# A change to a kernel

A Trainium2 kernel in raw Bass. Each change is traced through the code before it is run; then its result is given, and at the end why.

## The inputs

From the reference program:

~~~python
kernel_name = 'mk_decoder_preln_d1_seqx_r4_30eed7'
~~~

The reference program's inputs, by name, type and shape:

~~~text
x: float32 [8, 256, 256]
ctx_1024: float32 [8, 256, 256]
L0_attn_w1: float32 [256, 256]
L0_attn_w2: float32 [256, 256]
L0_attn_w3: float32 [256, 256]
L0_attn_conv_w: float32 [256, 1, 3]
L0_attn_conv_b: float32 [256]
L0_attn_A_w: float32 [512, 256]
L0_attn_A_b: float32 [512]
L0_attn_B_w: float32 [512, 256]
L0_attn_B_b: float32 [512]
L0_attn_C_w: float32 [256, 512]
L0_attn_C_b: float32 [256]
L0_attn_D_w: float32 [256, 256]
L0_attn_D_b: float32 [256]
L0_attn_dl_w: float32 [512, 256]
L0_attn_dl_b: float32 [512]
L0_xattn_WQ: float32 [256, 256]
L0_xattn_bQ: float32 [256]
L0_xattn_WK: float32 [256, 256]
L0_xattn_bK: float32 [256]
L0_xattn_WV: float32 [256, 256]
L0_xattn_bV: float32 [256]
L0_xattn_WO: float32 [256, 256]
L0_xattn_bO: float32 [256]
L0_ffn_router_w: float32 [8, 256]
L0_ffn_w1: float32 [8, 256, 1024]
L0_ffn_w2: float32 [8, 1024, 256]
~~~

## The kernel

This version passes the check below. Parts that the changes do not touch are left out, as marked.

~~~python
from contextlib import ExitStack
import concourse.bass as bass
from concourse import mybir
F32 = mybir.dt.float32
F32R = mybir.dt.float32r
BF16 = mybir.dt.bfloat16
F16 = mybir.dt.float16
U32 = mybir.dt.uint32
ALU = mybir.AluOpType
ACT = mybir.ActivationFunctionType
AX = mybir.AxisListType
P = 128
B, L, D = 8, 256, 256
N = B * L
DC = D // P
NT = N // P
BLK = 512
TPB = BLK // P
# ... lines 19 to 21 left out
HEADS, HD = 16, 16
SCALE = 1.0 / HD ** 0.5
E, K, FF = 8, 2, 1024
FC = FF // P
CAP = int(1.25 * N * K / E) + 1
ST = 6
SP_ = -(-CAP // (ST * 4)) * 4
# ... lines 29 to 33 left out
NEG = -1e30
VP = 2 * HD
MIX = {}
# ... lines 37 to 53 left out
    def sb(name, shape, dt=F32):
        return ctx.enter_context(nc.sbuf_tensor(f"{prefix}_{name}", shape, dt))
# ... lines 56 to 58 left out
def ge(eng, sem, value):
    if value > 0:
        eng.wait_ge(sem, value)
class Chain:
    def __init__(self, eng, sem):
        self.eng, self.sem, self.n = eng, sem, 0
    def step(self, ins):
        self.n += 1
        ins.then_inc(self.sem, 1)
    def settled(self):
        self.eng.wait_ge(self.sem, self.n)
def split_product(pe, out, parts, first=True, last=True):
    n = 0
    for (lh, ll), (rh, rl) in parts:
        for a, b in ((lh, rh), (lh, rl), (ll, rh)):
            mm = pe.matmul(out, a, b, start=first and n == 0, stop=last and n == 3 * len(parts) - 1)
            n += 1
    return mm
def variance_and_mean(dve, own, ve_sem, st, mom, ve, s):
# ... lines 78 to 81 left out
    own.step(dve.tensor_scalar(mom[:, 0, s], mom[:, 1, s], 0.5, None, ALU.mult))
    own.step(dve.scalar_tensor_tensor(mom[:, 2, s], mom[:, 2, s], 0.25, mom[:, 2, s], ALU.mult, ALU.mult))
    own.step(dve.tensor_scalar(mom[:, 3, s], mom[:, 3, s], 1.0 / D, EPS, ALU.mult, ALU.add))
    own.settled()
    dve.tensor_tensor(ve[:, s], mom[:, 2, s], mom[:, 3, s], ALU.add).then_inc(ve_sem, 1)
def constants(nc, ctx):
# ... lines 88 to 94 stand in the diff
    pool.memset(c["mhalf"][:, :], -0.5).then_inc(S["zero"], 1)
    pool.memset(c["ident"][:, :], 0.0).then_inc(S["zero"], 1)
    pool.wait_ge(S["zero"], 2)
    pool.affine_select(out=c["ident"][:, :], in_=c["ident"][:, :], compare_op=ALU.not_equal, fill=1.0, base=0,
                       pattern=[[-1, P]], channel_multiplier=1).then_inc(S["ident"], 1)
def other_constants(pool, S, c):
# ... lines 101 to 117 stand in the diff
HIGH_ORDER = ("w1", "dl_w", "A_w", "B_w", "D_w", "WQ", "w2")
LOW_VECTOR = ("w1", "dl_w", "A_w", "B_w", "D_w")
LOW_GPSIMD = ("WQ", "w2")
PAIRS = ("Q", "T", "D", "W1", "W2", "TC", "W3", "K", "V", "C", "TQ")
def mixer_and_projections(nc, sems, c, x_sb, bo, a, disp, qd, kd, vd):
    with ExitStack() as ctx:
        sb, pb = memory(ctx, nc, "m")
        S = sems["m"]
# ... lines 126 to 150 left out
        vf = sb("vf", [P, TPB, HEADS * VP])
        banks = [pb(f"bank{n}", [P, BLK]) for n in range(8)]
        def weights(name, k, m0, m):
            at, _, out = MIX[name]
            s = slice(at + k * out + m0, at + k * out + m0 + m)
            return wh[:, s], wl[:, s]
        def columns(name):
            at, kc, out = MIX[name]
# ... lines 159 to 172 left out
        def pair(i, name, n):
            return banks[4 + 2 * ((len(PAIRS) * i + PAIRS.index(name)) % 2) + n]
# ... lines 175 to 181 stand in the diff
            @block.sync
            def _(sp):
                def weight(name, sem):
                    at, kc, out = MIX[name]
                    src = a["L0_xattn_" + name] if name in ("WQ", "WK", "WV") else a["L0_attn_" + name]
                    sp.dma_start(stage[:, at:at + kc * out].rearrange("p (k o) -> p k o", k=kc),
                                 src.rearrange("(k p) o -> p k o", p=P)).then_inc(S[sem], 16)
# ... lines 189 to 193 left out
                def load_context(i):
                    ge(sp, S["cT"], DC * i)
                    sp.dma_start(cin[:, :, :], rows(a["ctx_1024"], i)).then_inc(S["c_in"], 16)
                def store(i, dst, sem, done):
                    sp.wait_ge(S[done], DC * (i + 1))
                    for e in range(2):
                        for n, part in enumerate((qkh, qkh, qkl) if dst is qd else (qkh, qkl, qkh)):
                            sp.dma_start(dst.rearrange("(k e s q) n -> e s q k n", k=DC, e=2, s=3)[e, n][:, :, i * BLK:(i + 1) * BLK],
                                         part[64 * e:64 * e + 64, :, :].bitcast(F32)).then_inc(S[sem], 16)
                def store_v(i):
                    sp.wait_ge(S["vf"], 2 * (i + 1))
                    sp.dma_start(vd[i * BLK:(i + 1) * BLK, :].rearrange("(t p) v -> p t v", p=P), vf[:, :, :]).then_inc(S["v_st"], 16)
                load_x(0)
                weight("w1", "in_w1")
                for dst, src in ((cw, a["L0_attn_conv_w"].rearrange("(k p) t -> p k t", p=P)), (cb, a["L0_attn_conv_b"])):
                    sp.dma_start(dst[:], src).then_inc(S["in_conv"], 16)
# ... lines 210 to 212 left out
                for dst, src in ((dlb, a["L0_attn_dl_b"]), (Ab, a["L0_attn_A_b"]), (Bb, a["L0_attn_B_b"]),
                                 (Cb, a["L0_attn_C_b"]), (Db, a["L0_attn_D_b"])):
                    sp.dma_start(dst[:], src).then_inc(S["in_bias"], 16)
# ... lines 216 to 225 left out
                for dst, src in ((bq, a["L0_xattn_bQ"]), (bk, a["L0_xattn_bK"]), (bv[:, 0:D], a["L0_xattn_bV"].to_broadcast([P, D])),
                                 (bv[:, D:2 * D], a["L0_xattn_bV"].to_broadcast([P, D])),
                                 (bo, a["L0_xattn_bO"].to_broadcast([P, D]))):
                    sp.dma_start(dst[:, :], src).then_inc(S["in_rest"], 16)
                for i in range(NBLK + 2):
# ... lines 231 to 237 left out
                    if i == 1:
                        sp.wait_ge(S["blank"], 1)
# ... lines 240 to 242 left out
                sp.wait_ge(S["q_st"], 96 * NBLK)
                sp.wait_ge(S["k_st"], 96 * NBLK)
                sp.wait_ge(S["v_st"], 16 * NBLK)
                sp.wait_ge(S["blanked"], 16 * E)
            @block.gpsimd
            def _(pool):
# ... lines 249 to 260 left out
                def low(name, out, src, high, high_sem, n, count):
                    pool.wait_ge(S[high_sem], count)
                    pool.tensor_tensor(out[:, n, :], src, high[:, n, :].bitcast(F32), ALU.subtract).then_inc(S[name], 1)
# ... lines 264 to 276 left out
                for i in range(NBLK + 2):
# ... lines 278 to 284 left out
                    if i == 0:
                        low_weights(("w2", "w3"))
                        power(3, ve1, rstd1, slice(2 * TPB, NT))
                        split_done(pool, "D_w")
# ... lines 289 to 295 stand in the diff
                    if now:
                        g_low(i, 1)
# ... lines 298 to 307 left out
            def _(act):
                def high_weights(names, sem):
                    first, last = columns(names[0]).start, columns(names[-1]).stop
                    act.wait_ge(S[sem[0]], sem[1])
                    act.activation(wh[:, first:last], stage[:, first:last], ACT.Copy).then_inc(S["wh"], 1)
                def normed(i):
                    act.wait_ge(S["off1"], 1 if i == 1 else 2)
                    ge(act, S["xT"], DC * i)
                    ge(act, S["qT"], DC * (i - 2))
                    for t in range(TPB):
                        n = TPB * i + t
                        act.activation(xn[:, t, :], tile(n), ACT.Identity, bias=off1[:, n:n + 1], scale=rstd1[:, n:n + 1])\
                            .then_inc(S["xn"], 1)
                def x_high(i):
                    for k in range(DC):
                        act.wait_ge(S["xT"], DC * i + k + 1)
                        ge(act, S["v"], 2 * (i - 1))
                        act.activation(xbh[:, k, :], pair(i - 1, "T", k)[:, :], ACT.Copy).then_inc(S["xh"], 1)
                def before_conv(i, m):
# ... lines 327 to 329 left out
                    src = pair(i - 1, "W1", m)[:, :]
                    act.activation(ypad[:, m, :, 1:L + 1], src.rearrange("p (b l) -> p b l", b=2), ACT.Copy)
                    act.activation(cv[:, m, :], src, ACT.Identity, bias=cb[:, m:m + 1], scale=cw[:, m, 1:2]).then_inc(S["tap"], 1)
# ... lines 333 to 336 left out
                def s_high(i, m):
# ... lines 338 to 340 left out
                    act.activation(sh[:, m, :], cv[:, m, :], ACT.Copy).then_inc(S["sh"], 1)
# ... lines 342 to 482 left out
            def _(pe):
                def turn(out, src, sem, each=None):
                    for k in range(DC):
                        for t in range(TPB):
                            if each and k == 0:
                                pe.wait_ge(S[each[0]], each[1] + t + 1)
                            mm = pe.transpose(out[k][:, t * P:(t + 1) * P], src[:, t, k * P:(k + 1) * P], c["ident"][:, :])
# ... lines 490 to 543 left out
                def w3(i):
# ... lines 545 to 548 left out
                    for n in range(2):
                        for j in range(2):
# ... lines 551 to 562 left out
                            mm = pe.matmul(out, *parts[-1], start=False, stop=True, skip_group_check=True)
# ... lines 564 to 571 left out
                def values(i):
                    ge(pe, S["x_out"], 2 * i)
                    pe.wait_ge(S["dx"], DC * (i + 1))
                    for n in range(2):
                        for j in range(2):
                            tok = slice((2 * n + j) * P, (2 * n + j + 1) * P)
                            mm = split_product(pe, pair(i, "V", n)[:, j * D:(j + 1) * D],
# ... lines 579 to 627 left out
            def _(dve):
# ... lines 629 to 685 left out
                    dve.scalar_tensor_tensor(e[:, n % 2, :], ring("A", m)[:, :], Ab[:, m:m + 1], e[:, n % 2, :],
                                             ALU.add, ALU.mult).then_inc(S["ring"], 1)
# ... lines 688 to 708 left out
                def summed(i, m):
# ... lines 710 to 714 left out
                    for b in range(2):
                        s = slice(b * L, (b + 1) * L)
                        src = pair(i, "C", m)[:, s]
# ... lines 718 to 723 left out
                def normed(i):
                    dve.wait_ge(S["rstd"], i + 4)
                    dve.wait_ge(S["xT"], DC * upto(i + 3))
                    for t in range(TPB):
                        n = TPB * i + t
                        dve.tensor_scalar(xn[:, t, :], tile(n), mom2[:, 0, n:n + 1], rstd2[:, n:n + 1],
                                          ALU.subtract, ALU.mult).then_inc(S["xn2"], 1)
# ... lines 731 to 738 left out
                def value(i, n):
# ... lines 740 to 743 left out
                    for s in range(2):
                        ins = dve.tensor_tensor(v_rows(n, s), v_heads(pair(i, "V", n), s), v_heads(bv, s), ALU.add)
# ... lines 746 to 753 left out
                dve.tensor_scalar(cw[:, :, :], cw[:, :, :], 0.5, None, ALU.mult).then_inc(S["half"], 1)
                dve.tensor_scalar(cb[:, :], cb[:, :], 0.5, None, ALU.mult).then_inc(S["half"], 1)
# ... lines 756 to 769 left out
                dve.tensor_tensor(CDb[:, :], Cb[:, :], Db[:, :], ALU.add).then_inc(S["half"], 1)
# ... lines 771 to 848 left out
def attention_route_experts(nc, sems, c, x_sb, bo, wo_w, router_w, qd, kd, vd, md, disp, w1, w2, out):
    W1 = DC * FF
    W2 = FC * D
    HU = 2 * FC
    TU = 2 * DC
    FG = E * FC
    TOK, E0, DW, WS = D, D + 1, D + 2, D + 3
    GR = 2 * B
    NS = 3 * GR
# ... lines 858 to 864 stand in the diff
        A, S, R, F = sems["a"], sems["w"], sems["r"], sems["f"]
        x3 = sb("x3", [P, NT, XW])
        rw, wo = sb("rw", [P, DC, E]), sb("wo", [P, DC, D])
        st, mom = sb("st", [P, TPB, 6]), sb("mom", [P, 4, TPB])
        ve, rstd, off = sb("ve", [P, TPB]), sb("rstd", [P, TPB]), sb("off", [P, TPB])
        xt = sb("xt", [P, DC, BLK])
        m8, i8 = sb("m8", [P, TPB, 8]), sb("i8", [P, TPB, 8], U32)
        ef, hot = sb("ef", [P, K, TPB]), sb("hot", [P, K, TPB, E])
        both = sb("both", [P, NT, E], BF16)
        tmp, rank = sb("tmp", [P, K, TPB, E]), sb("rank", [P, K, TPB])
# ... lines 875 to 877 left out
        one, wr = sb("one", [P, TPB]), sb("wr", [P, TPB])
# ... lines 879 to 882 left out
        with ExitStack() as early:
            sba, pba = memory(early, nc, "a")
# ... lines 885 to 895 stand in the diff
        rows = [sb(f"rows{n}", [SP_, ST, XW]) for n in range(2)]
        ws, wm, to = sb("ws", [SP_, 2, ST]), sb("wm", [SP_, ST]), sb("to", [SP_, 3, ST], U32)
        xh = [sb(f"xh{n}", [P, DC, SLOTS], F32R) for n in range(2)]
        xl = [sb(f"xl{n}", [P, DC, SLOTS], F32R) for n in range(2)]
        th, v = sb("th", [P, 2, HALF]), sb("v", [P, 4, HALF])
        hh, hl = sb("hh", [P, 3, SLOTS], F32R), sb("hl", [P, 3, SLOTS], F32R)
# ... lines 902 to 908 stand in the diff
            return m[:, :].rearrange("p (k f) -> p k f", k=DC)[:, :, f * P:(f + 1) * P]
        def w2_piece(m, f):
            return m[:, f * D:(f + 1) * D]
        def half(n):
            return slice(n * HALF, (n + 1) * HALF)
        def due(t, offset):
            i, r = divmod(t - offset, 12)
            return i if r == 0 and 0 <= i < NBLK else None
# ... lines 917 to 919 left out
        with nc.Block(no_gpsimd_drain=True) as block:
            @block.sync
            def _(sp):
                def lay(g):
                    b, k = divmod(g, 2)
                    ge(sp, A["st"], 3 * (g - ITEMS + 1))
                    for m, src in ((q3[g % ITEMS], qd), (k3[g % ITEMS], kd)):
                        rows = src.rearrange("(k e s r p) n -> k e (s r) p n", k=DC, e=2, s=3, r=HD)
                        for e in range(2):
# ... lines 929 to 936 stand in the diff
                        sp.dma_start(q3[g % ITEMS][at:at + 2, :, :].bitcast(F32),
                                     md.rearrange("(g n e p) t -> g e n p t", n=2, e=2, p=4)[g, e]).then_inc(A[f"m_in{g % 2}"], 16)
                def values(b):
                    ge(sp, A["pv"], 6 * (b - 1))
                    sp.dma_start(v32[b % 2][:, :, :], vd[b * L:(b + 1) * L, :].rearrange("(t p) v -> p t v", p=P))\
# ... lines 942 to 954 left out
                def store_base(i):
                    sp.wait_ge(S["base"], i + 1)
# ... lines 957 to 959 left out
                sp.wait_ge(A["minus"], 2 * ITEMS)
# ... lines 961 to 963 left out
                sp.dma_start(rw[:, :, :], router_w.rearrange("(k p) e -> p k e", p=P)).then_inc(S["rw"], 16)
                for h in range(2):
                    for j in range(4):
                        at = 2 * HD * j + HD * h
                        src = wo_w.rearrange("(k h j v) d -> h j v k d", k=DC, h=2, j=4)[h, j]
                        sp.dma_start(wo[at:at + HD, :, :], src).then_inc(S["rw"], 16)
# ... lines 970 to 992 left out
            def _(pool):
                def with_bias(i):
                    m = x_sb[:, i * TPB * D:(i + 1) * TPB * D].rearrange("p (t d) -> p t d", d=D)
                    pool.tensor_tensor(m, m, bo[:, :].unsqueeze(1).to_broadcast([P, TPB, D]), ALU.add).then_inc(S["xb"], 1)
# ... lines 997 to 999 left out
                def base(i):
                    pool.wait_ge(S["x3"], TPB * (i + 1))
                    m = x_sb[:, i * TPB * D:(i + 1) * TPB * D].rearrange("p (t d) -> p t d", d=D)
                    pool.tensor_tensor(m, m, x3[:, i * TPB:(i + 1) * TPB, 0:D], ALU.add).then_inc(S["base"], 1)
                def scatter(i, n):
                    t, k = divmod(n, K)
                    t += i * TPB
                    if n == 0:
                        pool.wait_ge(S["tok"], 1)
                        pool.wait_ge(R["si"], i + 1)
                        pool.wait_ge(R["wr"], 3 * (i + 1))
                    pool.indirect_dma_start(
                        out=disp, out_offset=bass.IndirectOffsetOnAxis(ap=si[:, k, t:t + 1], axis=0),
                        in_=x3[:, t, :], in_offset=None,
                        bounds_check=E * SLOTS - 1, oob_is_err=False).then_inc(R["sent"], 16)
                def low_w1(e, f):
                    pool.wait_ge(F["w1h"], FC * e + f + 1)
                    pool.tensor_tensor(w1_piece(w1l, f), w1_piece(s1[e % 2], f), w1_piece(w1h, f).bitcast(F32), ALU.subtract)\
                        .then_inc(F["w1l"], 1)
# ... lines 1019 to 1032 left out
                        out=out, out_offset=bass.IndirectOffsetOnAxis(ap=to[:, e % 3, t:t + 1], axis=0),
                        in_=y[e % 2][:, t, :], in_offset=None, bounds_check=N + SLOTS - 1, oob_is_err=True,
                        compute_op=ALU.add).then_inc(F["added"], 16)
# ... lines 1036 to 1046 stand in the diff
                    with_bias(i)
                for t in range(END):
                    if due(t, BOTH) is not None:
# ... lines 1050 to 1057 stand in the diff
                low(0)
                for e in range(E):
                    for f in range(FC):
                        g = FC * e + f
# ... lines 1062 to 1067 left out
                for t in range(ST):
                    give(E - 1, t)
                pool.wait_ge(F["added"], 16 * ST * E)
            @block.scalar
            def _(act):
                def exps(n):
# ... lines 1074 to 1086 stand in the diff
                    act.wait_ge(S["xT"], 2 * i + j + 1)
                    ge(act, S["lg"], i)
                    act.activation(xt[:, :, j * L:(j + 1) * L], bank0[:, :].rearrange("p (k t) -> p k t", k=DC), ACT.Copy)\
                        .then_inc(S["xt"], 1)
                def ratio(i):
                    act.wait_ge(R["d"], i + 1)
                    ge(act, R["wr"], 3 * i)
                    act.activation(ex[:, :], d[:, :], ACT.Exp).then_inc(R["ex"], 1)
                def high_w1(e, f):
                    act.wait_ge(F[f"s1_{e % 2}"], 16 * (e // 2 + 1))
                    ge(act, F["h"], HU * (e - 1) + 2 * f + 2)
                    act.activation(w1_piece(w1h, f), w1_piece(s1[e % 2], f), ACT.Copy).then_inc(F["w1h"], 1)
                def turned(e, n):
                    f, k = divmod(n, DC)
                    act.wait_ge(F["T"], TU * e + n + 1)
                    ge(act, F["h"], HU * (e - 1))
                    act.activation(xh[e % 2][:, k, half(f)], tb[n % 2][:, 0:HALF], ACT.Copy).then_inc(F["xh"], 1)
# ... lines 1104 to 1107 left out
                def high(n):
# ... lines 1109 to 1111 left out
                    act.activation(hh[:, g % 3, half(u)], v[:, n % 4, :], ACT.Copy).then_inc(F["hh"], 1)
                def result(e, t):
                    if t < 2:
                        act.wait_ge(F["y"], 2 * e + 1)
                    else:
                        act.wait_ge(F["r"], FC * (e + 1))
                    act.wait_ge(F["ws"], e + 1)
# ... lines 1119 to 1140 stand in the diff
                    silu(n)
                for n in (0, 1):
                    high(n)
                for e in range(E):
                    for f in range(FC):
                        g = FC * e + f
# ... lines 1147 to 1151 left out
                        if e + 1 < E:
                            high_w1(e + 1, f)
                            if f in (3, 4):
                                turned(e + 1, 2 * (f - 3))
                                turned(e + 1, 2 * (f - 3) + 1)
                    for t in (0, 1, 4, 5):
                        result(e, t)
            @block.tensor
# ... lines 1160 to 1175 stand in the diff
                        pe.wait_ge(A[f"laid{g % ITEMS}"], LAID * (g // ITEMS + 1))
                    q, kx = q3[g % ITEMS], k3[g % ITEMS]
                    todo = [(p, e) for p in (range(4) if s == 0 else (2 * s - 2, 2 * s - 1)) for e in range(2)]
                    for n, (p, e) in enumerate(todo):
                        rows, keys = slice(64 * e, 64 * e + 3 * HD), P if s == 0 else L
                        tok = slice(0, P) if s == 0 else slice(P, L)
                        at = e * 4 * P + (p if s == 0 else p % 2) * keys
                        mm = pe.matmul(sbank[:, at:at + keys], q[rows, p, tok], kx[rows, p, 0:keys], start=False,
# ... lines 1184 to 1198 stand in the diff
                        pe.wait_ge(A[f"m_in{g % 2}"], 32 * (g // 2 + 1))
                    q, kx = q3[g % ITEMS], k3[g % ITEMS]
                    for p, e in heads(g, s):
                        rows = slice(64 * e, 64 * e + 3 * HD + 2)
                        tok = slice(P, L) if s == 2 else slice(0, L)
                        key = slice(P, L) if s == 2 else slice(0, P)
                        w = P if s == 2 else L
                        at = e * 4 * P + (p if s == 2 else p % 2) * w
                        mm = pe.matmul(tbank[:, at:at + w], kx[rows, p, key], q[rows, p, tok], start=False, stop=True,
                                       skip_group_check=True)
                    mm.then_inc(A["st"], 1)
                def weigh(n):
                    g, s = divmod(n, 3)
                    b, k = divmod(g, 2)
                    pe.wait_ge(A["exp"], n + 1)
# ... lines 1214 to 1245 stand in the diff
                    pe.wait_ge(A["o"], 2 * b + 2)
                    if b % 2 == 0:
# ... lines 1248 to 1250 left out
                    for t in range(2):
                        for k in range(DC):
                            at = (b % 2) * L + t * P
                            mm = pe.matmul(bank0[:, t * D:(t + 1) * D], ot[:, k, at:at + P], wo[:, k, :],
                                           start=k == 0, stop=k == DC - 1)
                    mm.then_inc(S["y"], 1)
                def x3_turn(i, j):
# ... lines 1258 to 1262 left out
                    for k in range(DC):
                        for t in range(2):
                            mm = pe.transpose(bank0[:, k * L + t * P:k * L + (t + 1) * P],
                                              x3[:, TPB * i + 2 * j + t, k * P:(k + 1) * P], c["ident"][:, :])
# ... lines 1267 to 1273 stand in the diff
                        for k in range(DC):
                            mm = pe.matmul(lb[:, t * E:(t + 1) * E], xt[:, k, t * P:(t + 1) * P], rw[:, k, :],
                                           start=k == 0, stop=k == DC - 1)
# ... lines 1277 to 1283 stand in the diff
                        t0 = max(n + 1 - TPB * i, 0)
                        pe.matmul(own[:, t0:TPB, :], c["onesb"][:, :],
                                  both[:, n, :].unsqueeze(1).to_broadcast([P, TPB - t0, E]),
                                  start=n == 0, stop=False, skip_group_check=True)
                    pe.matmul(own, c["before"][:, :], both[:, TPB * i:TPB * (i + 1), :], start=False, stop=True,
                              skip_group_check=True).then_inc(R["rb"], 1)
                def turn(e, n):
# ... lines 1291 to 1294 left out
                    for t in range(3):
                        mm = pe.transpose(tb[n % 2][:, t * SP_:(t + 1) * SP_], rows[e % 2][:, 3 * f + t, k * P:(k + 1) * P],
                                          c["ident"][0:SP_, 0:SP_])
                    mm.then_inc(F["T"], 1)
# ... lines 1299 to 1311 left out
                def result(g):
# ... lines 1313 to 1316 left out
                    for t in range(ST):
# ... lines 1318 to 1323 left out
                        for a, b in ((hh, w2h), (hh, w2l), (hl, w2h)):
                            mm = pe.matmul(eb[t // 2][0:SP_, (t % 2) * D:(t % 2 + 1) * D], a[:, g % 3, s], w2_piece(b, f),
                                           start=f == 0 and t % 2 == 0 and n == 0, stop=f == FC - 1 and n == 2,
                                           skip_group_check=True)
                            n += 1
                        if f == FC - 1 and t in (1, 3):
                            mm.then_inc(F["y"], 1)
                    mm.then_inc(F["r"], 1)
                for t in range(-LEAD, END):
                    u = t + LEAD
                    if batch_due(t) is not None:
                        project(batch_due(t))
                    for j in range(2):
                        if due(t, TURN + j) is not None:
                            x3_turn(due(t, TURN + j), j)
                    if due(t, LOGITS) is not None:
                        logits(due(t, LOGITS))
                    if due(t, RANKS) is not None:
                        ranks(due(t, RANKS))
                    if 0 <= t < NS:
                        turned_mask(t)
                    if u < NS:
                        mask(u)
                    if 0 <= t < NS:
# ... lines 1348 to 1355 stand in the diff
                    turn(0, n)
                hidden(0)
                for e in range(E):
                    for f in range(FC):
                        g = FC * e + f
# ... lines 1361 to 1367 left out
            def _(dve):
                own = Chain(dve, R["step"])
                step, settled = own.step, own.settled
                def maxima(u):
# ... lines 1372 to 1394 stand in the diff
                    dve.wait_ge(S["y"], b + 1)
                    m = x_sb[:, 2 * b * D:(2 * b + 2) * D]
# ... lines 1397 to 1403 left out
                def offset(i):
                    dve.wait_ge(S["rstd"], i + 1)
                    dve.scalar_tensor_tensor(off[:, :], mom[:, 0, :], -1.0, rstd[:, :], ALU.mult, ALU.mult).then_inc(S["off"], 1)
                def choose(i):
# ... lines 1408 to 1412 left out
                    for t in range(TPB):
                        dve.max_index(i8[:, t, :], m8[:, t, :], lb[:, t * E:(t + 1) * E]).then_inc(R["i8"], 1)
                    ge(dve, R["ex"], i)
                    dve.tensor_tensor(d[:, :], m8[:, :, 1], m8[:, :, 0], ALU.subtract).then_inc(R["d"], 1)
                    dve.wait_ge(R["i8"], TPB * (i + 1))
# ... lines 1418 to 1423 left out
                    dve.tensor_tensor(both[:, mine, :], hot[:, 0, :, :], hot[:, 1, :, :], ALU.add).then_inc(R["both"], 1)
                    dve.tensor_copy(x3[:, mine, E0], ef[:, 0, :]).then_inc(R["wr"], 1)
                    dve.wait_ge(R["ex"], i + 1)
# ... lines 1427 to 1430 left out
                    dve.tensor_tensor(x3[:, mine, WS], ex[:, :], wr[:, :], ALU.mult).then_inc(R["wr"], 1)
                    dve.wait_ge(R["wr"], 3 * i + 2)
                    dve.tensor_tensor(x3[:, mine, DW], wr[:, :], x3[:, mine, WS], ALU.subtract).then_inc(R["wr"], 1)
                def place(i):
                    mine = slice(TPB * i, TPB * (i + 1))
                    dve.wait_ge(R["rb"], i + 1)
                    counts = rb.rearrange("p (t e) -> p t e", t=TPB)
                    dve.tensor_tensor(tmp[:, :, :, :], counts.unsqueeze(1).to_broadcast([P, K, TPB, E]), hot[:, :, :, :],
                                      ALU.mult).then_inc(R["tmp"], 1)
                    dve.wait_ge(R["tmp"], i + 1)
                    step(dve.tensor_reduce(rank[:, :, :], tmp[:, :, :, :], AX.X, ALU.add))
                    settled()
                    step(dve.tensor_scalar(far[:, :, :], rank[:, :, :], float(CAP), float(FAR), ALU.is_ge, ALU.mult))
                    step(dve.scalar_tensor_tensor(at_[:, :, :], ef[:, :, :], float(SLOTS), rank[:, :, :], ALU.mult, ALU.add))
                    settled()
                    dve.tensor_tensor(si[:, :, mine], at_[:, :, :], far[:, :, :], ALU.add).then_inc(R["si"], 1)
                def split_w2(e, f):
                    dve.wait_ge(F[f"s2_{e % 2}"], 16 * (e // 2 + 1))
                    ge(dve, F["r"], FC * (e - 1) + f + 1)
                    step(dve.tensor_copy(w2_piece(w2h, f), w2_piece(s2[e % 2], f)))
                    settled()
                    dve.tensor_tensor(w2_piece(w2l, f), w2_piece(s2[e % 2], f), w2_piece(w2h, f).bitcast(F32), ALU.subtract)\
                        .then_inc(F["w2l"], 1)
# ... lines 1454 to 1462 left out
                def turned(e, n):
                    f, k = divmod(n, DC)
                    dve.wait_ge(F["xh"], TU * e + n + 1)
                    dve.tensor_tensor(xl[e % 2][:, k, half(f)], tb[n % 2][:, 0:HALF], xh[e % 2][:, k, half(f)].bitcast(F32),
                                      ALU.subtract).then_inc(F["xl"], 1)
                def gate(n):
# ... lines 1469 to 1472 left out
                    dve.scalar_tensor_tensor(v[:, n % 4, :], th[:, n % 2, :], 1.0, hb[n % 3][:, 0:HALF],
                                             ALU.add, ALU.mult).then_inc(F["v"], 1)
# ... lines 1475 to 1479 left out
                def result(e, t):
                    dve.wait_ge(F["y"], 2 * e + 2)
                    ge(dve, F["added"], 16 * ST * (e - 1))
                    dve.tensor_scalar(y[e % 2][:, t, :], eb[1][0:SP_, (t % 2) * D:(t % 2 + 1) * D], ws[:, e % 2, t:t + 1], None, ALU.mult)\
                        .then_inc(F["y_dve"], 1)
                for t in range(-LEAD, END):
# ... lines 1486 to 1493 stand in the diff
                        x2(batch_due(t))
                    if due(t, NORM) is not None:
# ... lines 1496 to 1505 stand in the diff
                gate(0)
                gate(1)
                low(0)
                for e in range(E):
                    for f in range(FC):
                        g = FC * e + f
# ... lines 1512 to 1526 left out
def build(nc, a, out):
    with ExitStack() as ctx:
        sems = {phase: Sems(ctx, nc, phase) for phase in "mawrf"}
        sb, _ = memory(ctx, nc, "g")
# ... lines 1531 to 1534 left out
        md = nc.dram_tensor("md", (2 * B * K * 8, L), F32).ap()
# ... lines 1536 to 1539 left out
        attention_route_experts(nc, sems, c, x_sb, bo, a["L0_xattn_WO"], a["L0_ffn_router_w"], qd, kd, vd, md, disp,
# ... lines 1541 to 1577 left out
~~~

## The check

Each version is built for the chip and then run in the instruction-level simulator with its race detector on. The run must end, and the outputs must be finite and agree with the reference within bounds. A version can fail by a data race, a semaphore race, a deadlock, NaN or inf, wrong values, a read of memory that it has not written, or a refusal by the build. The simulator fills memory that was never written with NaN and refuses most reads of bytes that still belong to an earlier tile.

## Change 1, to the kernel above

~~~diff
--- before.py
+++ after.py
@@ -88,7 +88,7 @@
     sb, _ = memory(ctx, nc, "c")
     return {
         "ident": sb("ident", [P, P]), "identb": sb("identb", [P, P], BF16), "identr": sb("identr", [P, P], F32R),
-        "mask": sb("mask", [P, P], BF16), "before": sb("before", [P, P], BF16), "onesb": sb("onesb", [P, P], BF16),
+        "mask": sb("mask", [P, P], BF16), "maskt": sb("maskt", [P, P], BF16), "before": sb("before", [P, P], BF16), "onesb": sb("onesb", [P, P], BF16),
         "blank": sb("blank", [SP_, ST, XW]), "mhalf": sb("mhalf", [P, NT]), "iota": sb("iota", [P, E]),
     }
 def first_constants(pool, S, c):
@@ -101,17 +101,20 @@
     pool.memset(c["blank"][:, :, :], 0.0).then_inc(S["zero"], 1)
     pool.memset(c["identb"][:, :], 0.0).then_inc(S["zero"], 1)
     pool.memset(c["mask"][:, :], 0.0).then_inc(S["zero"], 1)
+    pool.memset(c["maskt"][:, :], 0.0).then_inc(S["zero"], 1)
     pool.memset(c["onesb"][:, :], 1.0).then_inc(S["zero"], 1)
     pool.memset(c["before"][:, :], 1.0).then_inc(S["zero"], 1)
     for e in range(E):
         pool.memset(c["iota"][:, e:e + 1], float(e)).then_inc(S["zero"], 1)
-    pool.wait_ge(S["zero"], 7 + E)
+    pool.wait_ge(S["zero"], 8 + E)
     pool.iota(c["blank"][:, :, D:D + 1].bitcast(U32), [[1, ST], [1, 1]], base=N, channel_multiplier=ST)\
         .then_inc(S["blank"], 1)
     pool.affine_select(out=c["identb"][:, :], in_=c["identb"][:, :], compare_op=ALU.not_equal, fill=1.0, base=0,
                        pattern=[[-1, P]], channel_multiplier=1).then_inc(S["constant"], 1)
     pool.affine_select(out=c["mask"][:, :], in_=c["mask"][:, :], compare_op=ALU.is_ge, fill=NEG,
                        base=0, pattern=[[-1, P]], channel_multiplier=1).then_inc(S["constant"], 1)
+    pool.affine_select(out=c["maskt"][:, :], in_=c["maskt"][:, :], compare_op=ALU.is_ge, fill=NEG,
+                       base=0, pattern=[[1, P]], channel_multiplier=-1).then_inc(S["constant"], 1)
     pool.affine_select(out=c["before"][:, :], in_=c["before"][:, :], compare_op=ALU.is_ge,
                        fill=0.0, base=-1, pattern=[[1, P]], channel_multiplier=-1).then_inc(S["constant"], 1)
 RING = {"dl": (0, 2, 5, 8), "A": (1, 3, 6, 9), "B": (4, 7, 10, 11)}
@@ -175,7 +178,7 @@
         def upto(i):
             return min(i, NBLK)
         def v_rows(n, s):
-            return vf[:, 2 * n:2 * n + 2, :].rearrange("p t (k j q v) -> p (t k) j q v", k=DC, j=4, q=4)[:, :, :, 3 * s, :]
+            return vf[:, 2 * n:2 * n + 2, :].rearrange("p t (k j q v) -> p (t k) j q v", k=DC, j=4, q=4)[:, :, :, 2 * s, :]
         def v_heads(m, s):
             return m[:, :].rearrange("p (k s j v) -> p k s j v", s=2, j=4, v=HD)[:, :, s, :, :]
         with nc.Block() as block:
@@ -289,7 +292,7 @@
                     if now:
                         g_low(i, 0)
                     if i == 0:
-                        pool.memset(vf[:, :, :], 0.0).then_inc(S["vzero"], 1)
+                        pool.memset(vf[:, :, :], 1.0).then_inc(S["vzero"], 1)
                     if last and now:
                         z_low(i - 1, 0)
                         z_low(i - 1, 1)
@@ -858,7 +861,7 @@
     LEAD = 7
     ITEMS = 4
     LAID = 16 * 4
-    PROJECT, BOTH, NORM, TURN, LOGITS, RANKS, SEND = 8, 14, 16, 17, 21, 24, 25
+    PROJECT, BOTH, NORM, TURN, LOGITS, RANKS, SEND = 8, 14, 16, 19, 22, 24, 26
     END = 12 * (NBLK - 1) + SEND + TPB * K
     with ExitStack() as ctx:
         sb, pb = memory(ctx, nc, "w")
@@ -885,11 +888,12 @@
             q3 = [sba(f"q3_{n}", [P, 4, L], F32R) for n in range(ITEMS)]
             k3 = [sba(f"k3_{n}", [P, 4, L], F32R) for n in range(ITEMS)]
             v32 = [sba(f"v32_{n}", [P, 2, HEADS * VP]) for n in range(2)]
-            ones = sba("ones", [P, 2, VP])
-            nm = [sba(f"nm{n}", [P, 2, 2, 4]) for n in range(2)]
-            mt = [sba(f"mt{n}", [8, 2, L], F32R) for n in range(2)]
+            nm = [sba(f"nm{n}", [P, 2, 4, 2]) for n in range(2)]
+            mx = sba("mx", [P, 2, 2 * 8], F32R)
+            mt = [sba(f"mt{n}", [P, 32]) for n in range(2)]
             pr = [sba(f"pr{n}", [P, 8 * P]) for n in range(3)]
-            rc, ot = sba("rc", [P, L]), sba("ot", [P, DC, BLK])
+            po, rc = sba("po", [P, 2, DC * 4, VP]), sba("rc", [P, 2, DC * 4])
+            on, ot = sba("on", [P, L]), sba("ot", [P, DC, BLK])
             sbank, tbank = pba("scores", [P, 8 * P]), pba("turned", [P, 8 * P])
             obank = [pba(f"out{n}", [P, 4 * P]) for n in range(2)]
             bank0, bank1 = pba("shared0", [P, 4 * P]), pba("shared1", [P, 4 * P])
@@ -902,7 +906,7 @@
         y = [sb(f"y{n}", [SP_, ST, D]) for n in range(2)]
         b0, b1, b2, b3, b4, b5, b6, b7 = [pb(f"bank{n}", [P, 512]) for n in range(8)]
         tb, hb, eb = (b0, b1), (b2, b3, b7), (b4, b5, b6)
-        mt_bank, lb, rb = bank1[0:8, 0:L], bank1[:, L:L + TPB * E], bank1[:, L + TPB * E:L + 2 * TPB * E]
+        lb, rb = bank1[:, L:L + TPB * E], bank1[:, L + TPB * E:L + 2 * TPB * E]
         def tile(m, n):
             return m[:, n * D:(n + 1) * D]
         def w1_piece(m, f):
@@ -929,8 +933,8 @@
                             sp.dma_start(m[64 * e:64 * e + 3 * HD, :, :].bitcast(F32), rows[k, e][:, :, b * L:(b + 1) * L])\
                                 .then_inc(A[f"laid{g % ITEMS}"], 16)
                 def maxima(g):
-                    sp.wait_ge(A["ml"], g + 1)
-                    sp.dma_start(md.rearrange("(g n h) t -> g h n t", n=2, h=8)[g], mt[g % 2][:, :, :].bitcast(F32)).then_inc(A["md"], 16)
+                    sp.wait_ge(A["mx"], g + 1)
+                    sp.dma_start(md.rearrange("(g c) (t j q) -> g j (c t) q", c=16, t=2, q=32)[g], mt[g % 2][:, :]).then_inc(A["md"], 16)
                     sp.wait_ge(A["md"], 16 * (g + 1))
                     for e in range(2):
                         at = 64 * e + 3 * HD
@@ -1036,11 +1040,6 @@
                 for m in k3:
                     for e in range(2):
                         pool.memset(m[64 * e + 32:64 * e + 64, :, :].bitcast(F32), -1.0).then_inc(A["minus"], 1)
-                pool.wait_ge(A["minus"], 2 * ITEMS)
-                pool.memset(ones[:, :, :], 0.0).then_inc(A["ones"], 1)
-                pool.wait_ge(A["ones"], 1)
-                for n in range(2):
-                    pool.memset(ones[:, n, n * HD:(n + 1) * HD], 1.0).then_inc(A["ones"], 1)
                 pool.iota(x3[:, :, TOK:TOK + 1].bitcast(U32), [[P, NT], [1, 1]], base=0, channel_multiplier=1)\
                     .then_inc(S["tok"], 1)
                 for i in range(NBLK):
@@ -1050,8 +1049,8 @@
                         power(due(t, BOTH))
                     if due(t, TURN) is not None:
                         base(due(t, TURN))
-                    if t % 4 == 2 and t // 4 < FC:
-                        low_w1(0, t // 4)
+                    if t % 6 == 3 and t // 6 < FC:
+                        low_w1(0, t // 6)
                     for n in range(TPB * K):
                         if due(t, SEND + n) is not None:
                             scatter(due(t, SEND + n), n)
@@ -1074,13 +1073,9 @@
                     act.wait_ge(A["st"], n + 1)
                     ge(act, A["pv"], n - 2)
                     act.activation(pr[n % 3][:, :], tbank[:, :], ACT.Exp, scale=SCALE).then_inc(A["exp"], 1)
-                def maxima_high(g):
-                    act.wait_ge(A["mT"], g + 1)
-                    ge(act, A["md"], 16 * (g - 1))
-                    act.activation(mt[g % 2][:, 0, :], mt_bank, ACT.Copy).then_inc(A["mh"], 1)
-                def normed(i):
+                def normed(i, j):
                     act.wait_ge(S["off"], i + 1)
-                    for t in range(TPB):
+                    for t in (2 * j, 2 * j + 1):
                         act.activation(x3[:, TPB * i + t, 0:D], tile(x_sb, TPB * i + t), ACT.Identity,
                                        bias=off[:, t:t + 1], scale=rstd[:, t:t + 1]).then_inc(S["x3"], 1)
                 def x3_copy(i, j):
@@ -1119,22 +1114,19 @@
                     ge(act, F["added"], 16 * ST * (e - 1))
                     act.activation(y[e % 2][:, t, :], eb[t // 2][0:SP_, (t % 2) * D:(t % 2 + 1) * D], ACT.Copy,
                                    scale=ws[:, e % 2, t:t + 1]).then_inc(F["y_act"], 1)
-                maxima_high(0)
-                maxima_high(1)
                 for t in range(END):
                     if t < NS:
                         exps(t)
-                    if t % 3 == 2 and (t + 4) // 3 < GR:
-                        maxima_high((t + 4) // 3)
-                    if due(t, NORM) is not None:
-                        normed(due(t, NORM))
+                    for j in range(2):
+                        if due(t, NORM + 1 + j) is not None:
+                            normed(due(t, NORM + 1 + j), j)
                     for j in range(2):
                         if due(t, TURN + j) is not None:
                             x3_copy(due(t, TURN + j), j)
                     if due(t, LOGITS) is not None:
                         ratio(due(t, LOGITS))
-                    if t % 4 == 2 and t // 4 < FC:
-                        high_w1(0, t // 4)
+                    if t % 6 == 3 and t // 6 < FC:
+                        high_w1(0, t // 6)
                 for n in range(TU):
                     turned(0, n)
                 for n in (0, 1):
@@ -1160,16 +1152,19 @@
             def _(pe):
                 def heads(g, s):
                     return [(p, e) for p in range(4) for e in range(2) if s == 2 or p // 2 == s]
+                def corners(bank, start, m, stationary):
+                    for n, (e, r) in enumerate(((0, 0), (1, 1), (0, 1), (1, 0))):
+                        half = slice(64 * r, 64 * r + 64)
+                        out = bank[:, e * 4 * P:(e + 1) * 4 * P].rearrange("q (p k) -> q p k", p=m)
+                        pe.matmul(out[:, :, start + 64 * r:start + 64 * r + 64], stationary[half, :],
+                                  c["identb"][half, half].unsqueeze(1).to_broadcast([64, m, 64]),
+                                  start=n < 2, stop=False, skip_group_check=True)
                 def mask(u):
-                    s = u % 3
                     ge(pe, A["nm"], u)
-                    for e in range(2):
-                        bank = sbank[:, e * 4 * P:(e + 1) * 4 * P]
-                        out = bank.rearrange("q (p k) -> q p k", p=4) if s == 0 else \
-                            bank.rearrange("q (p k) -> q p k", p=2)[:, :, P:2 * P]
-                        n = 4 if s == 0 else 2
-                        pe.matmul(out, c["identb"][:, :], c["mask"][:, :].unsqueeze(1).to_broadcast([P, n, P]),
-                                  start=True, stop=False, skip_group_check=True)
+                    if u % 3 == 0:
+                        corners(sbank, 0, 4, c["maskt"])
+                    else:
+                        corners(sbank, P, 2, c["maskt"])
                 def scores(u):
                     g, s = divmod(u, 3)
                     if s == 0:
@@ -1184,15 +1179,8 @@
                                        stop=True, skip_group_check=True)
                     mm.then_inc(A["s"], 1)
                 def turned_mask(n):
-                    s = n % 3
                     ge(pe, A["exp"], n)
-                    for e in range(2):
-                        bank = tbank[:, e * 4 * P:(e + 1) * 4 * P]
-                        out = bank.rearrange("k (p q) -> k p q", p=4) if s == 2 else \
-                            bank.rearrange("k (p q) -> k p q", p=2)[:, :, 0:P]
-                        m = 4 if s == 2 else 2
-                        pe.matmul(out, c["mask"][:, :], c["identb"][:, :].unsqueeze(1).to_broadcast([P, m, P]),
-                                  start=True, stop=False, skip_group_check=True)
+                    corners(tbank, 0, 4 if n % 3 == 2 else 2, c["mask"])
                 def turned(n):
                     g, s = divmod(n, 3)
                     if s == 0:
@@ -1214,32 +1202,17 @@
                     if s == 0:
                         ge(pe, A["o"], g - 1)
                         pe.wait_ge(A[f"v_in{b % 2}"], 16 * (b // 2 + 1))
-                        if g == 0:
-                            pe.wait_ge(A["ones"], 3)
                     t, w = (1, P) if s == 2 else (0, L)
                     for h in ((0, 1) if s == 2 else (s,)):
-                        for part in range(2):
-                            for j in range(4):
-                                jj, e = divmod(j, 2)
-                                p = 2 * h + jj
-                                at = e * 4 * P + (p if s == 2 else p % 2) * w
-                                head = 8 * k + 2 * j + h
-                                lhs = ones[:, h, :] if part else v32[b % 2][:, t, head * VP:(head + 1) * VP]
-                                mm = pe.matmul(obank[g % 2][32 * j:32 * j + 32, part * L + L - w:part * L + L], lhs,
-                                               pr[n % 3][:, at:at + w], start=s == 0 and part == 0, stop=True,
-                                               skip_group_check=True)
+                        for j in range(4):
+                            jj, e = divmod(j, 2)
+                            p = 2 * h + jj
+                            at = e * 4 * P + (p if s == 2 else p % 2) * w
+                            head = 8 * k + 2 * j + h
+                            mm = pe.matmul(obank[g % 2][32 * j:32 * j + 32, (h + 1) * L - w:(h + 1) * L],
+                                           v32[b % 2][:, t, head * VP:(head + 1) * VP], pr[n % 3][:, at:at + w],
+                                           start=s == 0, stop=True, skip_group_check=True)
                     mm.then_inc(A["pv"], 1)
-                def turn_maxima(g):
-                    pe.wait_ge(A["nm"], 3 * g + 3)
-                    ge(pe, A["ml"], g)
-                    i = (3 * g - 4 - LOGITS) // 12
-                    ge(pe, R["i8"], TPB * (i + 1))
-                    i = (3 * g - 4 - RANKS) // 12
-                    ge(pe, R["tmp"], i + 1)
-                    for q in range(2):
-                        mm = pe.matmul(mt_bank[:, q * P:(q + 1) * P], nm[g % 2][:, q, :, :].rearrange("p e h -> p (e h)"),
-                                       c["ident"][:, :], start=True, stop=True)
-                    mm.then_inc(A["mT"], 1)
                 def project(b):
                     if b == 0:
                         pe.wait_ge(S["rw"], 16 * 9)
@@ -1267,7 +1240,6 @@
                     mm.then_inc(S["xT"], 1)
                 def logits(i):
                     pe.wait_ge(S["xt"], 2 * (i + 1))
-                    pe.wait_ge(A["ml"], min(4 * i + 9, GR))
                     ge(pe, R["i8"], TPB * i)
                     ge(pe, R["tmp"], i)
                     for t in range(TPB):
@@ -1277,7 +1249,6 @@
                     mm.then_inc(S["lg"], 1)
                 def ranks(i):
                     pe.wait_ge(R["both"], i + 1)
-                    pe.wait_ge(A["ml"], min(4 * i + 10, GR))
                     ge(pe, R["tmp"], i)
                     own = rb.rearrange("p (t e) -> p t e", t=TPB)
                     for n in range(TPB * (i + 1) - 1):
@@ -1348,8 +1319,6 @@
                         turned(t)
                     if u < NS:
                         scores(u)
-                    if t % 3 == 2 and 0 <= (t + 4) // 3 < GR:
-                        turn_maxima((t + 4) // 3)
                     if 1 <= t <= NS:
                         weigh(t - 1)
                 for n in range(TU):
@@ -1372,23 +1341,32 @@
                     g, s = divmod(u, 3)
                     dve.wait_ge(A["s"], u + 1)
                     if s == 0:
-                        ge(dve, A["mT"], g - 1)
-                        src, dst = sbank[:, :].rearrange("q (h k) -> q h k", h=8), nm[g % 2][:, 0, :, :].rearrange("q e h -> q (e h)")
+                        src, dst = sbank[:, :].rearrange("q (e p k) -> q e p k", e=2, p=4), nm[g % 2][:, :, :, 0]
                     else:
-                        src = sbank[:, :].rearrange("q (e p k) -> q e p k", e=2, p=2)
-                        dst = nm[g % 2][:, 1, :, 2 * s - 2:2 * s]
+                        src, dst = sbank[:, :].rearrange("q (e p k) -> q e p k", e=2, p=2), nm[g % 2][:, :, 2 * s - 2:2 * s, 1]
                     dve.tensor_reduce(dst, src, AX.X, ALU.max).then_inc(A["nm"], 1)
-                def maxima_low(g):
-                    dve.wait_ge(A["mh"], g + 1)
-                    dve.tensor_tensor(mt[g % 2][:, 1, :], mt_bank, mt[g % 2][:, 0, :].bitcast(F32), ALU.subtract).then_inc(A["ml"], 1)
+                def turn_maxima(g):
+                    dve.wait_ge(A["nm"], 3 * g + 3)
+                    ge(dve, A["mx"], g)
+                    flat = nm[g % 2][:, :, :, :].rearrange("q e p t -> q (e p t)")
+                    step(dve.tensor_copy(mx[:, 0, :], flat))
+                    settled()
+                    step(dve.tensor_tensor(mx[:, 1, :], flat, mx[:, 0, :].bitcast(F32), ALU.subtract))
+                    settled()
+                    ge(dve, A["md"], 16 * (g - 1))
+                    dve.transpose(mt[g % 2][:, :], mx[:, :, :].rearrange("q n c -> q (n c)").bitcast(F32)).then_inc(A["mx"], 1)
                 def divide(g):
                     b, k = divmod(g, 2)
                     dve.wait_ge(A["pv"], 3 * g + 3)
-                    step(dve.reciprocal(rc[:, :], obank[g % 2][:, L:2 * L]))
+                    step(dve.transpose(po[:, :, :, :].rearrange("p h j r -> p (h j r)"), obank[g % 2][:, :]))
+                    settled()
+                    step(dve.reciprocal(rc[:, :, :], po[:, :, :, HD]))
+                    settled()
+                    step(dve.tensor_tensor(on[:, :].rearrange("p (j h v) -> p h j v", h=2, v=HD), po[:, :, :, 0:HD],
+                                           rc[:, :, :].unsqueeze(3).to_broadcast([P, 2, 2 * 4, HD]), ALU.mult))
                     settled()
                     ge(dve, S["y"], b - 1)
-                    dve.tensor_tensor(ot[:, k, (b % 2) * L:(b % 2 + 1) * L], obank[g % 2][:, 0:L], rc[:, :], ALU.mult)\
-                        .then_inc(A["o"], 1)
+                    dve.transpose(ot[:, k, (b % 2) * L:(b % 2 + 1) * L], on[:, :]).then_inc(A["o"], 1)
                 def x2(b):
                     i, j = divmod(b, 2)
                     dve.wait_ge(S["xb"], i + 1)
@@ -1486,8 +1464,8 @@
                     u = t + LEAD
                     if u < NS:
                         maxima(u)
-                    if t % 3 == 2 and 0 <= (t + 4) // 3 < GR:
-                        maxima_low((t + 4) // 3)
+                    if u < NS and u % 3 == 2:
+                        turn_maxima(u // 3)
                     if t % 3 == 0 and 1 <= t // 3 <= GR:
                         divide(t // 3 - 1)
                     if batch_due(t) is not None:
@@ -1496,10 +1474,10 @@
                         offset(due(t, NORM))
                     if due(t, LOGITS) is not None:
                         choose(due(t, LOGITS))
-                    if due(t, RANKS) is not None:
-                        place(due(t, RANKS))
-                    if t >= 0 and t % 4 == 1 and t // 4 < FC:
-                        split_w2(0, t // 4)
+                    if due(t, RANKS + 1) is not None:
+                        place(due(t, RANKS + 1))
+                    if t % 6 == 5 and 0 <= t // 6 < FC:
+                        split_w2(0, t // 6)
                 slot_weights(0)
                 for n in range(TU):
                     turned(0, n)
~~~

### Trace

1. The diff, in its order.
 - Constants: new `maskt` [P,P] BF16, its memset and `affine_select`; the `zero` count goes from 7+E to 8+E.
 - `v_rows` takes index `2 * s` instead of `3 * s`; `vf` is memset to 1.0.
 - Schedule: TURN 17→19, LOGITS 21→22, SEND 25→26; RANKS stays 24 and DVE's place moves to RANKS+1.
 - Buffers: `ones` goes; `nm` becomes [P,2,4,2]; `mx`, `po`, `on` are new; `mt` is [P,32]; `mt_bank` goes.
 - SP `maxima` waits `A["mx"]` and stores `mt` with a new view of `md`.
 - Pool: the `ones` setup goes; `low_w1`, with `high_w1` on ACT and `split_w2` on DVE, runs every sixth t.
 - ACT: `maxima_high` goes; `normed` is split by j at NORM+1+j.
 - PE: masks by `corners`; `weigh` without the ones part; `turn_maxima` goes, with the `ml` waits in `logits` and `ranks`.
 - DVE: `maxima`, `turn_maxima`, and `divide` with transposes.

2. `maskt`. One memset is added and the wait becomes `8 + E`, so the count matches. `affine_select` with pattern `[[1, P]]` and multiplier -1 keeps column − partition ≥ 0, the transpose of `mask`. Its bytes are written before the select, and the select adds one `constant` increment. A waiter that counts `constant` may be in a left-out line, so that count cannot be settled.

3. `v_rows`. `vf` has 512 columns as (k=2, j=4, q=4, v=16). A head is 32 columns, and h = s occupies q = 2s and 2s+1. Index 2s therefore puts values in the first 16 columns and leaves 1.0 in the last 16. Every row of `obank` at 32j+16..31 then holds the sum of weights.

4. `weigh`. At s=0 four matmuls write quadrants j=0..3, columns 0..255, with `start=s == 0`. By the Trainium skill's PSUM page this clears the bank's bits per quadrant, so s=1 at columns 256..511 overwrites, and s=2 adds to columns 128..255 and 384..511. The removed wait on `A["ones"]` belongs to a removed buffer. Closed by `start=s == 0`.

5. `divide`. The first transpose gives po[32j+qc, h, qb, r]=obank[32j+r, 256h+32qb+qc] in 32×32 blocks. `rc` is the reciprocal at r=16. `on` puts 16h+v inside block qb, and the last transpose gives row 32j+16h+v, token 32qb+qc. That agrees with `wo`'s `at = 2 * HD * j + HD * h`. Each internal step is followed by `settled()`. `obank` is read only before the `o` increment, and the s=0 matmul waits `A["o"]`.

6. Maxima. For u=3g+2, DVE waits `nm` 3g+3, writes `mx` high, settles, writes `mx` low, settles, then transposes. Column n·16+e·8+p·2+t becomes partition 32j+that number. The store's (c t) with c=n·8+e·4+p lands at row 16g+c, column 128t+32j+q, which is what the reader `"(g n e p) t"` takes. Reuse of `mt` waits `md` 16(g−1), and reuse of `mx` waits `A["mx"]` g. The DMA has 4×32×32 against 128×32 elements: equal in number, different in shape. Whether the builder takes unequal shapes is not settled by the printed lines.

7. `corners`. Order (0,0), (1,1), (0,1), (1,0), start for the first two. Each e is its own bank (512 fp32). The first matmul clears bank e=0 with rows r=0, the second clears bank e=1 with rows r=1. The third (e=0, r=1) writes other columns with bits clear, so it overwrites. Output partitions are all 128; both off-diagonal halves of each stationary are covered, since rows 0..63 contribute columns 0..63 only. The row halves alternate between banks: (e0,r0) with (e1,r1), then (e0,r1) with (e1,r0). Is there a collision of row tiles in one bank? The second and third use the same r, in different banks; the first and third share bank e=0 from different row tiles with one matmul between. The skill states that matmuls start and complete in program order, but warns that different row tiles may not hit one bank at once; the possibility stays small, because the third follows a matmul on its own row tile.

8. Bank1. With `mt_bank` gone only `lb` and `rb` remain. `logits` waits `i8` and `tmp`, `ranks` waits `both` i+1, which follows `i8` on DVE. The removed `ml` waits go with the removed buffer.

9. Weight pieces. t%6==3 gives t=3..45 for f=0..7, and t%6==5 gives 5..47; END = 36+26+8 = 70, so all eight are issued.

10. TURN on PE. In one iteration the order is `project(batch_due(t))`, then `x3_turn(due(t, TURN + j), j)`. `x3_turn(0,0)` is now at t=19 and `x3_turn(0,1)` at t=20. When is `project(2)`? The body of `batch_due` is left out. The divides fix its pace: `divide(g)` is at t=3(g+1), `project(b)` needs `o` 2b+2, hence t ≥ 6b+6. With PROJECT=8 and two items of three steps per batch it is 8+6b, which agrees with BOTH=14 following b=1. So `project(2)` is at t=20, ahead of `x3_turn(0,1)`.

11. Does that order matter? Both write `bank0`: `project` writes `bank0[:, t * D:(t + 1) * D]`, t=0,1, and `x3_turn` writes all 512 columns. Before the change the order was project 0, 1 (t=8, 14), turns at 17 and 18, project 2 at 20. Now it is turn (0,0) at 19, project 2 at 20, turn (0,1) after it.

12. What holds `project(2)` back? Its printed wait is `A["o"]` 6; the lines under `if b % 2 == 0:` are left out. In the passing code the bank must have been read by ACT's `x3_copy(0,1)` before `project(2)` overwrites it. No printed wait gives this: at t=19 `weigh(18)` waits `exp` 19, and ACT does `exps(18)` before `x3_copy(0,1)` at its t=18; `logits(0)`, which waits `xt` 2, came at t=21. So the even-b branch has to hold a wait for both copies of the preceding block, `S["xt"]` ≥ 2 for b=2.

13. With that wait, the second `xt` increment comes from `x3_copy(0,1)`, which waits `S["xT"]` 2·0+1+1 = 2. The second `xT` increment is issued by `x3_turn(0,1)`, behind `project(2)` on the PE queue. PE waits for ACT, and ACT waits for a PE instruction queued behind that wait. No other line increments `xT`. Were the hidden wait missing, `project(2)` could overwrite `bank0` during the ACT copy instead, a data race.

14. Other schedule changes: `base(i)` at 19+12i precedes `power(i+1)` at 26+12i, and it waits `x3`, so `off` and `rstd` are safe. `scatter(i-1,0)` falls at 14+12i, after `power(i)` in the same iteration. `place` at 25 precedes SEND at 26.

15. Ranking. The cycle at t=20 is met on every schedule, given the wait that the passing order needs. The DMA shape, the `corners` row tiles and a bank0 race are only possible. Forecast: PE stops in `project(2)`, ACT at `x3_copy(0,1)`, and the run deadlocks.

Verdict before the run: it deadlocks (chance of passing: 12 in 100).

### Result

The version failed with a data race.

~~~text
PsumBankConflict: PSUM bank conflict (core 0): PE WRITE(a_scores) and the earlier PE WRITE(a_scores) both use PSUM bank 0, partitions 0-31, and nothing orders them: the earlier instruction is PE instruction #977 and engine PE is only synchronized with PE instructions through #976. PSUM collision: two Tensor Engine matmuls from different row tiles (stationary operands at SBUF partitions 0 and 64, tiling mode 64x128) write the same PSUM bank quadrant (partitions 0-127 and 0-127) without ordering. The PE array runs different row tiles of one tiling mode concurrently; on trn2 this is NRT error 1004 (PSUM_COLLISION) at 4 or more fp32 columns per matmul and silently wrong sums at 1-2 columns.
Prior Instruction I-4848 :  PE Matmult out=[dt.float32@a_scores_set:[[1024, 128], [128, 4], [1, 64]]] in=[dt.bfloat16@c_identb_set:[[128, 64], [0, 4], [1, 64]], dt.bfloat16@c_maskt_set:[[128, 64], [1, 128]]] start_tensor_calc=True stop_tensor_calc=False tile_size=(64, 128) tile_position=(0, 0) 
Current Instruction I-4850 :  PE Matmult out=[dt.float32@a_scores_set+64:[[1024, 128], [128, 4], [1, 64]]] in=[dt.bfloat16@c_identb_set+8256:[[128, 64], [0, 4], [1, 64]], dt.bfloat16@c_maskt_set+8192:[[128, 64], [1, 128]]] start_tensor_calc=False stop_tensor_calc=False tile_size=(64, 128) tile_position=(64, 0) 
~~~

## Trying a fix

Step 7 weighed this fault and called it small. Instruction #977, I-4848, is `corners` at r=0, SBUF partition 0; I-4850 is r=1, partition 64, for the same `a_scores` bank 0. Queue order does not separate row tiles. The repair needs 128-row masks; step 13's likely cycle is mended by issuing `project` after the turns and `turned`.

~~~diff
--- before.py
+++ after.py
@@ -1154,10 +1154,9 @@
                     return [(p, e) for p in range(4) for e in range(2) if s == 2 or p // 2 == s]
                 def corners(bank, start, m, stationary):
-                    for n, (e, r) in enumerate(((0, 0), (1, 1), (0, 1), (1, 0))):
-                        half = slice(64 * r, 64 * r + 64)
+                    for e in range(2):
                         out = bank[:, e * 4 * P:(e + 1) * 4 * P].rearrange("q (p k) -> q p k", p=m)
-                        pe.matmul(out[:, :, start + 64 * r:start + 64 * r + 64], stationary[half, :],
-                                  c["identb"][half, half].unsqueeze(1).to_broadcast([64, m, 64]),
-                                  start=n < 2, stop=False, skip_group_check=True)
+                        pe.matmul(out[:, :, start:start + P], stationary[:, :],
+                                  c["identb"][:, :].unsqueeze(1).to_broadcast([P, m, P]),
+                                  start=True, stop=False, skip_group_check=True)
                 def mask(u):
                     ge(pe, A["nm"], u)
@@ -1303,6 +1302,4 @@
                 for t in range(-LEAD, END):
                     u = t + LEAD
-                    if batch_due(t) is not None:
-                        project(batch_due(t))
                     for j in range(2):
                         if due(t, TURN + j) is not None:
@@ -1322,4 +1319,6 @@
                     if 1 <= t <= NS:
                         weigh(t - 1)
+                    if batch_due(t) is not None:
+                        project(batch_due(t))
                 for n in range(TU):
                     turn(0, n)
~~~

One full-height matmul per bank gives the same mask, and the 48-row and 50-row products follow it as they did in the passing kernel. `project(2)` now comes after `x3_turn(0,1)` and after `turned(20)`, which `exps(20)` needs before ACT can reach `x3_copy(0,1)`. The remaining risk lies in the left-out waits and in the new transposes or the store to `md`, none of which has yet run to the end. A pass is more likely than not. Chance of passing: 72 in 100.

The patched version failed with a data race.

~~~text
RaceCondition: Serialization hazard (Pool instruction with Q7 core 0 writing SBUF partitions 32-47 then Pool instruction with Q7 core 2 writing SBUF partitions 32-47): the earlier instruction is Pool instruction #85 and engine Pool is only synchronized with Pool instructions through #78 when the current instruction issues; two Q7 cores both reading, or both writing, the same 16 SBUF partitions at the same time can corrupt data and hang the Pool engine (seen on trn2 hardware). Make the Pool engine wait for the earlier instruction's completion before it issues the current one.
Earlier instruction:
I-2930 :  PL Memset out=[dt.float32@a_k3_3_set+32768:[[1024, 32], [1, 1024]]] mode=Const constant=3212836864  update:S[a_minus]++1
Current instruction:
I-2932 :  PL Iota out=[dt.uint32@w_x3_set+256:[[4160, 128], [260, 16]]] pattern=[[128, 16], [1, 1]] base=0 channel_multiplier=1  update:S[w_tok]++1
~~~

### A second try, on top of the first

The bank conflict of the first try no longer shows, and this fault, which it hid, does; the run does not yet test the `project` order. The memset on `k3_3` starts at partition 32, so its core 0 writes partitions 32-47. The iota into `x3` starts at partition 0, where core 2 writes them. The message has Pool synchronized through #78 only, and the memset is #85. Change 1 removed `pool.wait_ge(A["minus"], 2 * ITEMS)` with the `ones` setup, though it also held every later Pool instruction behind the memsets. A repair has to wait for all eight increments, 2 × `ITEMS`, before the iota. Later printed Pool compute instructions follow that wait in the queue, so one place covers them; the `ones` setup itself stays out.

~~~diff
--- before.py
+++ after.py
@@ -1041,4 +1041,5 @@
                     for e in range(2):
                         pool.memset(m[64 * e + 32:64 * e + 64, :, :].bitcast(F32), -1.0).then_inc(A["minus"], 1)
+                pool.wait_ge(A["minus"], 2 * ITEMS)
                 pool.iota(x3[:, :, TOK:TOK + 1].bitcast(U32), [[P, NT], [1, 1]], base=0, channel_multiplier=1)\
                     .then_inc(S["tok"], 1)
~~~

Four `k3` buffers with two memsets each give exactly eight increments, the same threshold that SP already waits for, and the memsets precede the wait on Pool, so it cannot block. It orders the shifted cores before the iota and before `with_bias`. What remains is a fault further on: the maxima path through `mt` and `md`, the transposes of `divide`, or the new place of `project` against left-out waits. None has yet been run through, but each checks on paper. Chance of passing: 76 in 100.

The patched version passed the check.

The pass confirms the masks and the restored `minus` wait together: the bank conflict left with the first try, the Q7 hazard with the second. Both are cured in the code; neither was tried on a chip. The patch gives up the 64-row split of the masks. "The repair needs 128-row masks" is too strong: a semaphore wait between the row tiles would also order them. Moving `project` rests on a guess at left-out waits, and no run tested it alone.

## Why change 1 failed

Two rules decide the runs. The first is stated by the message and by the Trainium skill's PSUM page: different row tiles may not write one bank and quadrant at once, and software must order them. Queue order, disjoint columns and a matmul on another bank in between do not. Before the change each mask matmul had full 128-row operands, so the masks made no such pair.

The second concerns Pool. The Trainium skill's GPSIMD page says that consecutive Pool instructions are no barrier between the Q7 cores. The cores are counted from the start partition of the operand, so a memset that starts at partition 32 or 96 and an instruction that starts at 0 give the same 16 partitions to different cores. It does not matter that `k3` and `x3` are different buffers. The removed wait for `2 * ITEMS` had kept the two apart.

A chip may show the bank fault too, if the two writes overlap in time: the named matmuls write 256 columns each, and the page measures error 1004 from 4 columns per matmul.

The trace in hindsight. Step 7 had the pair: it wrote that "the first and third share bank e=0 from different row tiles", and quoted the skill's warning. It then let it go because "the possibility stays small, because the third follows a matmul on its own row tile". That matmul is on the other bank and orders nothing. Program order of starts and completions still leaves matmuls overlapping.

Steps 1 and 4 took the `ones` setup away as a whole. Step 4 closed the wait on `A["ones"]`, but no step looked at the wait on `A["minus"]` that stood in the same removed lines and served the memsets that stayed.

Steps 12 and 13 made a deadlock out of a wait that is not printed, and step 15 ranked it above the row tiles, the wrong way round for this run. The failing version stopped earlier. The patched version moves `project`, so the cycle is neither confirmed nor refuted.

Step 6 left the DMA's shape open; the build accepted it, and the patched version passed with that DMA unchanged.

To carry over. When a matmul is split into pieces on different row tiles, list for each PSUM bank and quadrant the start partition of every stationary that writes it; two different row tiles of one tiling mode without a wait or an explicit drain between them are a collision, even on disjoint columns and with another matmul in between. When a setup is removed with its buffer, check for each wait in it which instructions that stay it was holding apart.
